# A change to a kernel

A Trainium2 kernel in raw Bass. Each change is traced through the code before it is run; then its result is given, and at the end why.

## The inputs

From the reference program:

~~~python
kernel_name = 'mk_perceiver_d1_seqx_r4_e09b77'
~~~

The reference program's inputs, by name, type and shape:

~~~text
x: float32 [16, 64, 512]
ctx_2048: float32 [16, 1601, 512]
L0_xattn_q_w: float32 [512, 512]
L0_xattn_q_b: float32 [512]
L0_xattn_k_w: float32 [512, 512]
L0_xattn_k_b: float32 [512]
L0_xattn_v_w: float32 [512, 512]
L0_xattn_v_b: float32 [512]
L0_xattn_k_img_w: float32 [512, 512]
L0_xattn_k_img_b: float32 [512]
L0_xattn_v_img_w: float32 [512, 512]
L0_xattn_v_img_b: float32 [512]
L0_xattn_o_w: float32 [512, 512]
L0_xattn_o_b: float32 [512]
L0_xattn_norm_q_w: float32 [512]
L0_xattn_norm_k_w: float32 [512]
L0_xattn_norm_k_img_w: float32 [512]
L0_attn_w_q: float32 [512, 512]
L0_attn_w_k: float32 [512, 512]
L0_attn_w_v: float32 [512, 512]
L0_attn_w_o: float32 [512, 512]
L0_ffn_SU_ug: float32 [512]
L0_ffn_SU_dp: float32 [2048]
L0_ffn_Wscale_ug: float32 [4096]
L0_ffn_Wscale_dp: float32 [512]
L0_ffn_W_up: float32 [2048, 512]
L0_ffn_W_gate: float32 [2048, 512]
L0_ffn_W_down: float32 [512, 2048]
~~~

## The kernel

This version passes the check below. Parts that the changes do not touch are left out, as marked.

~~~python
from contextlib import ExitStack
import concourse.bass as bass
from concourse import mybir
ALU = mybir.AluOpType
ACT = mybir.ActivationFunctionType
F32 = mybir.dt.float32
F32R = mybir.dt.float32r
BF16 = mybir.dt.bfloat16
AX_X = mybir.AxisListType.X
P = 128
D = 512
C = D // P
B = 16
L = 64
NT = B * L // P
T = B * L
HD = 32
NP = 8
# ... lines 19 to 21 left out
UNITS = TXT // TU + 1
TILES = 3
KEYS = TXT + IU
INTER = 2048
NF = INTER // P
RND = 12582912.0
SM_SCALE = float(HD) ** -0.5
class Count:
    def __init__(self, eng, sem):
        self.eng, self.sem, self.base, self.n = eng, sem, 0, 0
    def step(self, ins):
        ins.then_inc(self.sem, 1)
        self.n += 1
    def settle(self):
        self.eng.wait_ge(self.sem, self.base + self.n)
def wait_from(eng, sem, value):
    if isinstance(value, int) and value <= 0:
        return
    eng.wait_ge(sem, value)
def unit_shape(u):
    return (TU, TU // TILES, u * TU) if u < UNITS - 1 else (IU, IU // TILES, TXT)
def layernorm(dve, me, src, dst, stats, mv, rstd, src_done, var_done, rstd_done, dst_done=None):
# ... lines 44 to 59 left out
def build_queries(nc, io, keep):
    with ExitStack() as ctx:
        def sb(name, shape, dt=F32):
            return ctx.enter_context(nc.sbuf_tensor(name, shape, dt))
        def ps(name):
            return ctx.enter_context(nc.psum_tensor(name, [P, 512], F32))
        def sem(name):
            return ctx.enter_context(nc.semaphore(name))
        x = sb("a_x", [P, NT, D])
        raw = sb("a_raw", [P, 2, C * D])
# ... lines 70 to 72 left out
        ident = sb("a_ident", [P, P])
        stats = sb("a_stats", [P, NT, 6])
        mv = sb("a_mv", [P, NT, 2])
        rstd = sb("a_rstd", [P, NT, 2])
        mhalf = sb("a_mhalf", [P, NT])
        xnT = sb("a_xnT", [P, 2, C, P])
        q = sb("a_q", [P, NT, D])
        junk = sb("a_junk", [P, D])
# ... lines 81 to 88 stand in the diff
        raw_in = [sem("a_raw_in0"), sem("a_raw_in1")]
        hi_done, lo_done = sem("a_hi_done"), sem("a_lo_done")
        dve_self, pool_self = sem("a_dve_self"), sem("a_pool_self")
        var_done, rstd_done, xn_done = sem("a_var_done"), sem("a_rstd_done"), sem("a_xn_done")
# ... lines 93 to 99 stand in the diff
            @block.sync
            def _(sp):
                sp.dma_start(x[:], io["x"]).then_inc(x_in, 16)
                sp.dma_start(ident[:], io["ident"]).then_inc(small_in, 16)
# ... lines 104 to 112 left out
                for c in range(C):
                    for half in range(2):
                        for v in range(2):
                            sp.wait_ge(qh_done, n + 1)
# ... lines 117 to 126 stand in the diff
                me.step(pool.memset(mhalf[:], -0.5))
                me.settle()
                pool.wait_ge(var_done, 1)
                pool.tensor_tensor(rstd[:, :, 0], rstd[:, :, 1], mhalf[:], ALU.pow).then_inc(rstd_done, 1)
                for n in range(4):
                    pool.wait_ge(hi_done, n + 1)
                    pool.tensor_tensor(keep["w_lo"][:, n, :], raw[:, n % 2, :],
                                       keep["w_hi"][:, n, :].bitcast(F32), ALU.subtract).then_inc(lo_done, 1)
                pool.wait_ge(ssq_done, 1)
                pool.tensor_tensor(rq[:, :, 0], rq[:, :, 1], mhalf[:], ALU.pow).then_inc(rq_done, 1)
            @block.scalar
            def _(act):
# ... lines 139 to 149 left out
                for c in range(C):
                    for half in range(2):
                        for v in range(2):
# ... lines 153 to 162 stand in the diff
            def _(dve):
                me = Count(dve, dve_self)
                dve.wait_ge(x_in, 16)
                layernorm(dve, me, x, x, stats, mv, rstd, None, var_done, rstd_done, xn_done)
# ... lines 167 to 180 left out
                for t in range(NT):
                    dve.tensor_scalar(q[:, t, :], q[:, t, :], rq[:, t, 0:1], None, ALU.mult).then_inc(q_done, 1)
                dve.wait_ge(w_done, 1)
                n = 0
                for c in range(C):
# ... lines 186 to 193 stand in the diff
            def _(pe):
                pe.wait_ge(small_in, 48)
# ... lines 196 to 225 left out
def build_cross(nc, io, keep):
    w_hi = keep["w_hi"][:].rearrange("p w (c n) -> p w c n", c=C)
    w_lo = keep["w_lo"][:].rearrange("p w (c n) -> p w c n", c=C)
    with ExitStack() as ctx:
        def sb(name, shape, dt=F32):
            return ctx.enter_context(nc.sbuf_tensor(name, shape, dt))
        def ps(name):
            return ctx.enter_context(nc.psum_tensor(name, [P, 512], F32))
        def sem(name):
            return ctx.enter_context(nc.semaphore(name))
        raw = sb("b_raw", [P, C * TU])
        hi = [sb("b_hi0", [P, C * TU], F32R), sb("b_hi1", [P, C * TU], F32R)]
        lo = [sb("b_lo0", [P, C * TU], F32R), sb("b_lo1", [P, C * TU], F32R)]
# ... lines 239 to 251 left out
        ident = sb("b_ident", [P, P])
        ones = sb("b_ones", [P, P])
# ... lines 254 to 257 left out
        mhalf = sb("b_mhalf", [P, TILES])
# ... lines 259 to 268 left out
        o_ps = ps("b_o")
        const_in, ctx_in, q_in, o_out = sem("b_const_in"), sem("b_ctx_in"), sem("b_q_in"), sem("b_o_out")
        hi_done, lo_done, zeroed = sem("b_hi_done"), sem("b_lo_done"), sem("b_zeroed")
# ... lines 272 to 274 left out
        v_mm, v_done, s_mm, s_done = sem("b_v_mm"), sem("b_v_done"), sem("b_s_mm"), sem("b_s_done")
# ... lines 276 to 279 left out
        dve_self, pool_self = sem("b_dve_self"), sem("b_pool_self")
        TT = (UNITS - 1) * TILES
        GROUPS = [(p, t0, 4) for p in range(NP) for t0 in range(0, TT, 4)] + [(p, TT, TILES) for p in range(NP)]
        NG = len(GROUPS)
# ... lines 284 to 286 left out
        LATE = NP - C
        def copied(eng, b, n):
            if n in by_act:
                eng.wait_ge(pta_done, len(by_act) * b + by_act.index(n) + 1)
            else:
                eng.wait_ge(ptv_done, len(by_dve) * b + by_dve.index(n) + 1)
# ... lines 293 to 295 left out
        with nc.Block() as block:
# ... lines 297 to 314 left out
                def step(b, last=False):
                    for u in range(2, UNITS):
                        load(b, u)
                    if not last:
                        load(b + 1, 0)
                    load_q(b, 1)
                    if not last:
                        load(b + 1, 1)
                        load_q(b + 1, 0)
                    sp.wait_ge(oT_done, b + 1)
                    sp.nop(nofuse=True)
                    sp.dma_start(keep["o_spill"][:, :, bass.ds(b * L, L)],
                                 oT[:].rearrange("p (c n) -> p c n", c=C)).then_inc(o_out, 16)
# ... lines 328 to 337 left out
            def _(pool):
# ... lines 339 to 341 left out
                pool.memset(mhalf[:], -0.5).then_inc(zeroed, 1)
                pool.wait_ge(zeroed, 4)
# ... lines 344 to 353 stand in the diff
                def step(b, bb, last=False):
                    for u in range(UNITS):
                        g = UNITS * b + u
                        n, m, _ = unit_shape(u)
                        if u + 1 < UNITS:
                            split(b, u + 1, (UNITS * bb + u + 1) % 2)
                        elif not last:
                            split(b + 1, 0, (UNITS * bb + u + 1) % 2)
                        pool.wait_ge(sq_done, C * g + 2)
                        wait_from(pool, norm_mm, g)
                        pool.tensor_tensor(ssum[:, 0:n], sq[:, 0, 0:n], sq[:, 1, 0:n], ALU.add).then_inc(pool_self, 1)
                        for oc in (2, 3):
                            pool.wait_ge(pool_self, 3 * g + oc - 1)
                            pool.wait_ge(sq_done, C * g + oc + 1)
                            ins = pool.tensor_tensor(ssum[:, 0:n], ssum[:, 0:n], sq[:, oc % 2, 0:n], ALU.add)
                            ins.then_inc(pool_self, 1)
                        if u == 0 and not (isinstance(b, int) and b == 0):
                            scale_img(b - 1)
                        pool.wait_ge(ms_done, g + 1)
                        pool.tensor_tensor(ms[0:m, 1, :], ms[0:m, 0, :], mhalf[0:m, :], ALU.pow).then_inc(r_done, 1)
                def scale_img(b):
                    pool.wait_ge(ratio_done, b + 1)
                    pool.wait_ge(eimg_done, NP * (b + 1))
                    pool.tensor_tensor(S[:, :, TXT:TXT + IMG], S[:, :, TXT:TXT + IMG],
                                       ratio[:].unsqueeze(2).broadcast_to([P, NP, IMG]), ALU.mult).then_inc(pimg_done, 1)
# ... lines 379 to 388 left out
            def _(act):
                def keys(b, u, oc):
# ... lines 391 to 395 left out
                    nc.scalar.activation(kh[:, oc, 0:n], k_ps[oc % 2][:, 0:n], ACT.Identity,
                                         bias=bias).then_inc(kh_done, 1)
                    if oc >= 2:
                        act.wait_ge(pool_self, 3 * g + 1)
                    else:
# ... lines 401 to 406 stand in the diff
                                         accum_out=sums[:, v, p:p + 1]).then_inc(eimg_done if v else etxt_done, 1)
                def finish(b):
# ... lines 409 to 411 left out
                    for n in by_act:
                        p, t0, k = GROUPS[n]
                        m = tile_shape(t0)[0]
                        act.wait_ge(pt_mm, NG * b + n + 1)
                        act.wait_ge(pv_mm, NG * b + n - 1)
                        nc.scalar.copy(pt[n % 2][0:m, 0:k, :],
                                       pt_ps[n % 4][0:m, 0:k * P].rearrange("p (k n) -> p k n", k=k)).then_inc(pta_done, 1)
# ... lines 419 to 441 stand in the diff
            @block.vector
            def _(dve):
                def keys(b, u, oc):
# ... lines 445 to 543 left out
            def _(pe):
                def keys(b, u, slot):
# ... lines 546 to 551 left out
                    pe.wait_ge(lo_done, g + 1)
                    for oc in range(C):
                        if u:
                            scores(b, u - 1, oc)
# ... lines 556 to 563 stand in the diff
                            pe.matmul(out, w_hi[:, w, c, o], h[:, c, :], start=c == 0, stop=False)
# ... lines 565 to 567 left out
                def values(b, u, slot, t):
                    g = UNITS * b + u
                    n, m, _ = unit_shape(u)
                    h = hi[slot][:, 0:C * n].rearrange("p (c n) -> p c n", c=C)
                    l = lo[slot][:, 0:C * n].rearrange("p (c n) -> p c n", c=C)
# ... lines 573 to 580 stand in the diff
                        pe.matmul(out, h[:, c, k], w_hi[:, w, c, :], start=c == 0, stop=False)
                        pe.matmul(out, h[:, c, k], w_lo[:, w, c, :], start=False, stop=False)
                        last = pe.matmul(out, l[:, c, k], w_hi[:, w, c, :], start=False, stop=c == C - 1)
                    last.then_inc(v_mm, 1)
# ... lines 585 to 667 left out
def build_self(nc, io, keep):
    with ExitStack() as ctx:
        def sb(name, shape, dt=F32):
            return ctx.enter_context(nc.sbuf_tensor(name, shape, dt))
        def ps(name):
            return ctx.enter_context(nc.psum_tensor(name, [P, 512], F32))
        def sem(name):
            return ctx.enter_context(nc.semaphore(name))
        x = keep["x"]
        attnT = sb("c_attnT", [P, C, T])
        xn = sb("c_xn", [P, NT, D])
        qT = sb("c_qT", [P, C, T])
        kT = sb("c_kT", [P, C, T])
        V = sb("c_V", [P, NT, D])
        wo = sb("c_wo", [P, C, D])
# ... lines 683 to 689 stand in the diff
        wscale = sb("c_wscale", [P, 4])
        ident = sb("c_ident", [P, P])
        identb = sb("c_identb", [P, P], BF16)
        ones = sb("c_ones", [P, P])
        mask = sb("c_mask", [P, L])
        block4 = sb("c_block4", [P, 4])
        mhalf = sb("c_mhalf", [P, NT])
        stats = sb("c_stats", [P, NT, 6])
        mv = sb("c_mv", [P, NT, 2])
        rstd = sb("c_rstd", [P, NT, 2])
# ... lines 700 to 712 left out
        t_ps = [ps("c_t0"), ps("c_t1")]
# ... lines 714 to 722 stand in the diff
        xq_done, xqT_mm, xqT_done = sem("c_xq_done"), sem("c_xqT_mm"), sem("c_xqT_done")
        diag_done, row_mm, row_done = sem("c_diag_done"), sem("c_row_mm"), sem("c_row_done")
        qk_mm, qk_done, v_mm, v_done = sem("c_qk_mm"), sem("c_qk_done"), sem("c_v_mm"), sem("c_v_done")
        qd_done, s_mm, s_done = sem("c_qd_done"), sem("c_s_mm"), sem("c_s_done")
        shift_done, exp_done, p_done = sem("c_shift_done"), sem("c_exp_done"), sem("c_p_done")
# ... lines 728 to 739 stand in the diff
                if half == 0 and t >= 1:
                    act.wait_ge(pv_mm, t)
                src = t_ps[half][:, :].rearrange("p (h n) -> p h n", h=8)
                for bb in range(2):
                    rows = slice(bb * L, (bb + 1) * L)
                    nc.scalar.copy(ptb[rows, half * 8:half * 8 + 8, bb, :], src[rows]).then_inc(pt_done, 1)
            act.wait_ge(pv_mm, t + 1)
            nc.scalar.copy(xn[:, t, :], o_ps[t % 2][:, :]).then_inc(o_done, 1)
# ... lines 748 to 778 stand in the diff
                    if t >= 1:
                        pool.wait_ge(s_mm, 2 * t)
                    for bb in range(2):
                        at = t * P + bb * L
                        pool.tensor_tensor(qd[:, bb, :, :, :].rearrange("p c e (h n) -> p c (e h) n", h=2),
                                           qT[:, :, at:at + L].unsqueeze(2).broadcast_to([P, C, 4, L]),
                                           block4[:].unsqueeze(1).unsqueeze(3).broadcast_to([P, C, 4, L]),
                                           ALU.mult).then_inc(qd_done, 1)
            @block.scalar
            def _(act):
# ... lines 789 to 798 stand in the diff
                        nc.scalar.copy(xqT[:, :, t * P:(t + 1) * P],
                                       t_ps[t % 2][:, 0:256].bitcast(BF16).rearrange("p (c n) -> p c n", c=C)
# ... lines 801 to 814 left out
            def _(dve):
# ... lines 816 to 832 left out
                dve.wait_ge(const_in, N_CONST)
                me.step(dve.tensor_tensor(vbs[:], vb[:, 0, :], vb[:, 1, :], ALU.add))
                me.settle()
# ... lines 836 to 856 stand in the diff
                for t in range(NT):
# ... lines 858 to 887 left out
                def probs(t):
                    slot = t % 2
                    s = S[:, slot, :, :, :].rearrange("p a b n -> p (a b) n")
                    dve.wait_ge(exp_done, t + 1)
                    me.step(dve.tensor_reduce(ssum[:, slot, :], s, AX_X, ALU.add))
                    me.settle()
                    me.step(dve.reciprocal(ssum[:, slot, :], ssum[:, slot, :]))
                    me.settle()
                    dve.tensor_tensor(s, s, ssum[:, slot, :].unsqueeze(2).broadcast_to([P, 2 * NP, L]),
# ... lines 897 to 905 stand in the diff
                    dve.wait_ge(y_mm, t + 1)
                    dve.scalar_tensor_tensor(out=x[:, t, :], in0=m_ps[t % 2][:, :], scalar=dq[:, t:t + 1], in1=x[:, t, :],
                                             op0=ALU.mult, op1=ALU.add).then_inc(x2_done, 1)
            @block.tensor
            def _(pe):
# ... lines 911 to 924 stand in the diff
                        pe.wait_ge(xq_done, n0 + t + 1)
# ... lines 926 to 1002 left out
def build_down(nc, io, keep):
    with ExitStack() as ctx:
        def sb(name, shape, dt=F32):
            return ctx.enter_context(nc.sbuf_tensor(name, shape, dt))
        def sem(name):
            return ctx.enter_context(nc.semaphore(name))
# ... lines 1009 to 1021 stand in the diff
                eng.wait_ge(sum_done, stage)
                eng.wait_ge(diff_done, stage)
            src, dst = wd[stage % 2], wd[(stage + 1) % 2]
# ... lines 1025 to 1029 left out
            ins.then_inc(done, 1)
        with nc.Block() as block:
            @block.sync
# ... lines 1033 to 1080 stand in the diff
        def sb(name, shape, dt=F32):
            return ctx.enter_context(nc.sbuf_tensor(name, shape, dt))
        def sem(name):
            return ctx.enter_context(nc.semaphore(name))
        x = keep["x"]
        xn = sb("z_xn", [P, NT, D])
        z_hi = sb("z_hi", [P, C, T], F32R)
        z_lo = sb("z_lo", [P, C, T], F32R)
        ident = sb("z_ident", [P, P])
# ... lines 1090 to 1092 left out
        mhalf = sb("z_mhalf", [P, NT])
        stats = sb("z_stats", [P, NT, 6])
        mv = sb("z_mv", [P, NT, 2])
        rstd = sb("z_rstd", [P, NT, 2])
        t_ps = [ctx.enter_context(nc.psum_tensor(f"z_t{i}", [P, 512], F32)) for i in range(4)]
        m_ps = [ctx.enter_context(nc.psum_tensor(f"z_m{i}", [P, 512], F32)) for i in range(4)]
        const_in, hadr_done, dve_self, zeroed = sem("z_const_in"), sem("z_hadr_done"), sem("z_dve_self"), sem("z_zeroed")
        var_done, rstd_done, xn_done = sem("z_var_done"), sem("z_rstd_done"), sem("z_xn_done")
        zT_mm, zh_done, zl_done = sem("z_zT_mm"), sem("z_zh_done"), sem("z_zl_done")
        y_mm, yh_done, yl_done = sem("z_y_mm"), sem("z_yh_done"), sem("z_yl_done")
# ... lines 1103 to 1105 left out
            def _(sp):
                for name, t in (("ident", ident), ("had", had), ("su_ug_cols", su)):
                    sp.dma_start(t[:], io[name]).then_inc(const_in, 16)
            @block.gpsimd
            def _(pool):
                pool.memset(mhalf[:], -0.5).then_inc(zeroed, 1)
                pool.wait_ge(zeroed, 1)
                pool.wait_ge(var_done, 1)
                pool.tensor_tensor(rstd[:, :, 0], rstd[:, :, 1], mhalf[:], ALU.pow).then_inc(rstd_done, 1)
            @block.scalar
            def _(act):
                act.wait_ge(const_in, 48)
                nc.scalar.copy(hadr[:], had[:]).then_inc(hadr_done, 1)
                for n, (c, half) in enumerate(GROUPS):
                    act.wait_ge(zT_mm, n + 1)
                    nc.scalar.activation(z_hi[:, c, half * 512:(half + 1) * 512], t_ps[n % 4][:, :], ACT.Copy,
                                         scale=su[:, c:c + 1]).then_inc(zh_done, 1)
                for n, (c, half) in enumerate(GROUPS):
                    act.wait_ge(y_mm, n + 1)
                    nc.scalar.copy(keep["y_hi"][:, c, half * 512:(half + 1) * 512], m_ps[n % 4][:, :]).then_inc(yh_done, 1)
# ... lines 1126 to 1161 left out
def build_ffn(nc, io, keep, out):
    HALF = T // 2
    with ExitStack() as ctx:
        def sb(name, shape, dt=F32):
            return ctx.enter_context(nc.sbuf_tensor(name, shape, dt))
        def sem(name):
            return ctx.enter_context(nc.semaphore(name))
        x, y_hi, y_lo = keep["x"], keep["y_hi"], keep["y_lo"]
        wraw = [sb(f"f_wraw{i}", [P, 2 * C * P]) for i in range(2)]
        whi = [sb(f"f_whi{i}", [P, 2, C, P], F32R) for i in range(2)]
        wlo = [sb(f"f_wlo{i}", [P, 2, C, P], F32R) for i in range(2)]
        h = sb("f_h", [P, 2, HALF])
# ... lines 1174 to 1191 stand in the diff
            act.wait_ge(h_done, n + 1)
            if half:
                act.wait_ge(y_mm, 4)
            nc.scalar.copy(h_hi[:, f, :], h[:, n % 2, :]).then_inc(hhi_done, 1)
        with nc.Block() as block:
# ... lines 1197 to 1214 stand in the diff
                for n in range(2 * NF):
                    pool.wait_ge(w_in[n % 2], 16 * (n // 2 + 1))
                    if n >= 2:
                        pool.wait_ge(u_mm, n - 1)
                    pool.tensor_copy(whi[n % 2][:].rearrange("p a c n -> p (a c n)"), wraw[n % 2][:]).then_inc(whi_done, 1)
                    pool.wait_ge(whi_done, n + 1)
                    pool.tensor_tensor(wlo[n % 2][:].rearrange("p a c n -> p (a c n)"), wraw[n % 2][:],
                                       whi[n % 2][:].rearrange("p a c n -> p (a c n)").bitcast(F32),
                                       ALU.subtract).then_inc(wlo_done, 1)
            @block.scalar
            def _(act):
                act.wait_ge(scales_done, 1)
                for half in range(2):
                    for f in range(NF):
                        n = half * NF + f
                        act.wait_ge(g_mm, n + 1)
                        if n >= 2:
# ... lines 1232 to 1243 stand in the diff
                    n = half * NF + f
# ... lines 1245 to 1249 left out
                for half in range(2):
                    for f in range(NF):
# ... lines 1252 to 1254 left out
                        dve.scalar_tensor_tensor(out=h[:, n % 2, :], in0=u_ps[n % 2][:, :], scalar=scales[:, 0, f:f + 1],
# ... lines 1256 to 1266 stand in the diff
                for half in range(2):
                    cols = slice(half * HALF, (half + 1) * HALF)
                    for f in range(NF):
                        n = half * NF + f
                        pe.wait_ge(wlo_done, n + 1)
                        for which, bank, done, mm in ((1, g_ps, gate_done, g_mm), (0, u_ps, h_done, u_mm)):
                            if n >= 2:
                                pe.wait_ge(done, n - 1)
                            for c in range(C):
                                pe.matmul(bank[n % 2][:, :], whi[n % 2][:, which, c, :], y_hi[:, c, cols], start=c == 0, stop=False)
                                pe.matmul(bank[n % 2][:, :], whi[n % 2][:, which, c, :], y_lo[:, c, cols], start=False, stop=False)
                                last = pe.matmul(bank[n % 2][:, :], wlo[n % 2][:, which, c, :], y_hi[:, c, cols],
# ... lines 1279 to 1285 stand in the diff
                            pe.wait_ge(y_done, n - 1)
                        tok = slice(t * P, (t + 1) * P)
                        for f in range(NF):
                            pe.matmul(y_ps[n % 2][:, :], h_hi[:, f, tok], wd_hi[:, f, :], start=f == 0, stop=False)
                            pe.matmul(y_ps[n % 2][:, :], h_hi[:, f, tok], wd_lo[:, f, :], start=False, stop=False)
                            last = pe.matmul(y_ps[n % 2][:, :], h_lo[:, f, tok], wd_hi[:, f, :], start=False, stop=f == NF - 1)
                        last.then_inc(y_mm, 1)
# ... lines 1293 to 1299 stand in the diff
        keep["w_hi"] = ctx.enter_context(nc.sbuf_tensor("w_hi", [P, 4, C * D], F32R))
        keep["w_lo"] = ctx.enter_context(nc.sbuf_tensor("w_lo", [P, 4, C * D], F32R))
        build_queries(nc, io, keep)
# ... lines 1303 to 1305 left out
    with ExitStack() as ctx:
        keep["x"] = ctx.enter_context(nc.sbuf_tensor("x", [P, NT, D], F32))
        build_self(nc, io, keep)
        keep["y_hi"] = ctx.enter_context(nc.sbuf_tensor("y_hi", [P, C, T], F32R))
        keep["y_lo"] = ctx.enter_context(nc.sbuf_tensor("y_lo", [P, C, T], F32R))
# ... lines 1311 to 1363 left out
    arrays, io = {}, {}
# ... lines 1365 to 1367 left out
        io[name] = nc.dram_tensor(f"in_{name}", a.shape, mybir.dt.from_np(a.dtype), kind="ExternalInput").ap()
# ... lines 1369 to 1373 left out
~~~

## The check

Each version is built for the chip and then run in the instruction-level simulator with its race detector on. The run must end, and the outputs must be finite and agree with the reference within bounds. A version can fail by a data race, a semaphore race, a deadlock, NaN or inf, wrong values, a read of memory that it has not written, or a refusal by the build. The simulator fills memory that was never written with NaN and refuses most reads of bytes that still belong to an earlier tile.

## Change 1, to the kernel above

~~~diff
--- before.py
+++ after.py
@@ -81,8 +81,8 @@
         ssq = sb("a_ssq", [P, NT])
         rq = sb("a_rq", [P, NT, 2])
         wqk = sb("a_wqk", [P, 2, C])
-        qh = sb("a_qh", [P, 2, 512], F32R)
-        ql = sb("a_ql", [P, 2, 512], F32R)
+        qh = sb("a_qh", [P, 4, 512], F32R)
+        ql = sb("a_ql", [P, 4, 512], F32R)
         t_ps = [ps("a_t0"), ps("a_t1")]
         q_ps = [ps("a_q0"), ps("a_q1")]
         x_in, small_in, wq_in = sem("a_x_in"), sem("a_small_in"), sem("a_wq_in")
@@ -93,7 +93,7 @@
         xT_mm, xT_done, q_mm = sem("a_xT_mm"), sem("a_xT_done"), sem("a_q_mm")
         ssq_done, rq_done, q_done = sem("a_ssq_done"), sem("a_rq_done"), sem("a_q_done")
         qT_mm, qh_done, ql_done = sem("a_qT_mm"), sem("a_qh_done"), sem("a_ql_done")
-        spilled = [sem("a_spilled0"), sem("a_spilled1")]
+        spilled = [sem(f"a_spilled{n}") for n in range(4)]
         w_done = sem("a_w_done")
         weights = ["k_w", "v_w", "k_img_w", "v_img_w"]
         with nc.Block() as block:
@@ -117,10 +117,10 @@
                             sp.wait_ge(ql_done, n + 1)
                             for part, src in enumerate((qh, ql)):
                                 sp.dma_start(keep["q_spill"][v, part, :, c, half * 512:(half + 1) * 512],
-                                             src[:, n % 2, :].bitcast(F32)).then_inc(spilled[n % 2], 16)
+                                             src[:, n % 4, :].bitcast(F32)).then_inc(spilled[n % 4], 16)
                             n += 1
                 for done in spilled:
-                    sp.wait_ge(done, 16 * n)
+                    sp.wait_ge(done, 8 * n)
             @block.gpsimd
             def _(pool):
                 me = Count(pool, pool_self)
@@ -153,10 +153,10 @@
                             act.wait_ge(qT_mm, n // 2 + 1)
                             if n % 2:
                                 act.wait_ge(ql_done, n)
-                            if n >= 2:
-                                act.wait_ge(spilled[n % 2], 32 * (n // 2))
-                                act.wait_ge(ql_done, n - 1)
-                            nc.scalar.activation(qh[:, n % 2, :], t_ps[(n // 2) % 2][:, :], ACT.Copy,
+                            if n >= 4:
+                                act.wait_ge(spilled[n % 4], 32 * (n // 4))
+                                act.wait_ge(ql_done, n - 3)
+                            nc.scalar.activation(qh[:, n % 4, :], t_ps[(n // 2) % 2][:, :], ACT.Copy,
                                                  scale=wqk[:, v, c:c + 1]).then_inc(qh_done, 1)
                             n += 1
             @block.vector
@@ -186,8 +186,8 @@
                     for half in range(2):
                         for v in range(2):
                             dve.wait_ge(qh_done, n + 1)
-                            dve.scalar_tensor_tensor(out=ql[:, n % 2, :], in0=t_ps[(n // 2) % 2][:, :],
-                                                     scalar=wqk[:, v, c:c + 1], in1=qh[:, n % 2, :].bitcast(F32),
+                            dve.scalar_tensor_tensor(out=ql[:, n % 4, :], in0=t_ps[(n // 2) % 2][:, :],
+                                                     scalar=wqk[:, v, c:c + 1], in1=qh[:, n % 4, :].bitcast(F32),
                                                      op0=ALU.mult, op1=ALU.subtract).then_inc(ql_done, 1)
                             n += 1
             @block.tensor
@@ -344,10 +344,6 @@
                 def split(b, u, slot):
                     g = UNITS * b + u
                     n = unit_shape(u)[0] * C
-                    pool.wait_ge(ctx_in, 16 * (g + 1))
-                    wait_from(pool, v_mm, TILES * (g - 1))
-                    pool.nop(nofuse=True)
-                    pool.tensor_copy(hi[slot][:, 0:n], raw[:, 0:n]).then_inc(hi_done, 1)
                     pool.wait_ge(hi_done, g + 1)
                     pool.tensor_tensor(lo[slot][:, 0:n], raw[:, 0:n], hi[slot][:, 0:n].bitcast(F32),
                                        ALU.subtract).then_inc(lo_done, 1)
@@ -401,6 +397,12 @@
                         wait_from(act, pool_self, 3 * g)
                     nc.scalar.activation(sq[:, oc % 2, 0:n], k_ps[oc % 2][:, 0:n], ACT.Square,
                                          bias=bias).then_inc(sq_done, 1)
+                def high(b, u, slot):
+                    g = UNITS * b + u
+                    n = unit_shape(u)[0] * C
+                    act.wait_ge(ctx_in, 16 * (g + 1))
+                    wait_from(act, v_mm, TILES * (g - 1))
+                    nc.scalar.copy(hi[slot][:, 0:n], raw[:, 0:n]).then_inc(hi_done, 1)
                 def exp(b, v, p):
                     cols = slice(0, TXT) if v == 0 else slice(TXT, TXT + IMG)
                     nc.scalar.activation(S[:, p, cols], S[:, p, cols], ACT.Exp, bias=nm[:, v, p:p + 1],
@@ -419,23 +421,31 @@
                     act.wait_ge(rs_mm, b + 1)
                     wait_from(act, oT_done, b)
                     nc.scalar.copy(rs_b[:], n_ps[:, 0:C * L]).then_inc(rs_done, 1)
-                def step(b):
+                def step(b, bb, last=False):
                     first = isinstance(b, int) and b == 0
                     for u in range(UNITS):
                         for oc in range(C):
                             keys(b, u, oc)
                             if u == 0 and not first:
-                                exp(b - 1, 0, LATE + oc) if LATE + oc < NP else None
+                                exp(b - 1, 0, LATE + oc)
+                        if u + 1 < UNITS:
+                            high(b, u + 1, (UNITS * bb + u + 1) % 2)
+                        elif not last:
+                            high(b + 1, 0, (UNITS * bb + u + 1) % 2)
                         if u == 0 and not first:
                             finish(b - 1)
                     act.wait_ge(max_done, 2 * b + 1)
                     for p in range(LATE):
                         exp(b, 0, p)
                 act.wait_ge(const_in, 80)
-                step(0)
-                step(1)
-                with act.Fori(2, B) as b:
-                    step(b)
+                high(0, 0, 0)
+                step(0, 0)
+                step(1, 1)
+                with act.Fori(1, B // 2 - 1) as i:
+                    step(2 * i, 0)
+                    step(2 * i + 1, 1)
+                step(B - 2, 0)
+                step(B - 1, 1, last=True)
                 for p in range(LATE, NP):
                     exp(B - 1, 0, p)
                 finish(B - 1)
@@ -556,8 +566,6 @@
                         elif not (isinstance(b, int) and b == 0):
                             scores(b - 1, UNITS - 1, oc)
                         wait_from(pe, kl_done, C * g + oc - 1)
-                        if u == 0 and oc < 2 and not (isinstance(b, int) and b < 2):
-                            copied(pe, b - 2, NG - 2 + oc)
                         out = k_ps[oc % 2][:, 0:n]
                         o = slice(oc * P, (oc + 1) * P)
                         for c in range(C):
@@ -573,8 +581,6 @@
                     w = 2 * (u // (UNITS - 1)) + 1
                     bank = (TILES * u + t) % 2
                     wait_from(pe, v_done, TILES * g + (0 if u == 0 and t < 2 else t - 1))
-                    if u == 0 and t < 2 and not (isinstance(b, int) and b == 0):
-                        copied(pe, b - 1, NG - 4 + t)
                     out = v_ps[bank][0:m, :]
                     k = slice(t * m, (t + 1) * m)
                     for c in range(C):
@@ -683,7 +689,7 @@
         ob_row = sb("c_ob_row", [P, D])
         vb = sb("c_vb", [P, 2, C])
         vbs = sb("c_vbs", [P, C])
-        wraw = sb("c_wraw", [P, 2, C * D])
+        wraw = sb("c_wraw", [P, 4, C * D])
         wb = sb("c_wb", [P, 4, C, D], BF16)
         asum = sb("c_asum", [P, 4])
         wmean = sb("c_wmean", [P, 4])
@@ -714,9 +720,9 @@
         m_ps = [ps("c_m0"), ps("c_m1")]
         s_ps = [ps("c_s0"), ps("c_s1")]
         o_ps = [ps("c_o0"), ps("c_o1")]
-        const_in, attn_in = sem("c_const_in"), sem("c_attn_in")
-        w_in = [sem("c_w_in0"), sem("c_w_in1")]
-        dve_self, pool_self, act_self = sem("c_dve_self"), sem("c_pool_self"), sem("c_act_self")
+        const_in, attn_in, x_in = sem("c_const_in"), sem("c_attn_in"), sem("c_x_in")
+        w_in = [sem(f"c_w_in{n}") for n in range(4)]
+        dve_self, act_self, wround_done = sem("c_dve_self"), sem("c_act_self"), sem("c_wround_done")
         abs_done, mean_mm, wscale_done, wb_done = sem("c_abs_done"), sem("c_mean_mm"), sem("c_wscale_done"), sem("c_wb_done")
         vb_done, x1_mm, x1_done = sem("c_vb_done"), sem("c_x1_mm"), sem("c_x1_done")
         zeroed, var_done, rstd_done = sem("c_zeroed"), sem("c_var_done"), sem("c_rstd_done")
@@ -728,12 +734,9 @@
         pt_mm, pt_done, pv_mm, o_done = sem("c_pt_mm"), sem("c_pt_done"), sem("c_pv_mm"), sem("c_o_done")
         y_mm, x2_done = sem("c_y_mm"), sem("c_x2_done")
         bit_weights = ["w_q", "w_k", "w_v", "w_o"]
-        CONSTS = (("ident", ident), ("ones", ones), ("mask", mask), ("v_b_cols", vb), ("o_b_row", ob_row),
-                  ("block4", block4), ("o_w", wo), ("x", x))
+        CONSTS = (("v_b_cols", vb), ("o_w", wo), ("ident", ident), ("ones", ones), ("mask", mask), ("o_b_row", ob_row),
+                  ("block4", block4))
         N_CONST = 16 * len(CONSTS)
-        def norm(pool):
-            pool.wait_ge(var_done, 1)
-            pool.tensor_tensor(rstd[:, :, 0], rstd[:, :, 1], mhalf[:], ALU.pow).then_inc(rstd_done, 1)
         def spread(act, t):
             for half in range(2):
                 act.wait_ge(pt_mm, 2 * t + half + 1)
@@ -748,31 +751,22 @@
         with nc.Block() as block:
             @block.sync
             def _(sp):
+                sp.dma_start(attnT[:], keep["o_spill"]).then_inc(attn_in, 16)
                 for name, t in CONSTS:
                     sp.dma_start(t[:], io[name]).then_inc(const_in, 16)
-                sp.dma_start(attnT[:], keep["o_spill"]).then_inc(attn_in, 16)
-                for n, name in enumerate(bit_weights):
-                    if n >= 2:
-                        sp.wait_ge(wb_done, n - 1)
-                    sp.dma_start(wraw[:, n % 2, :], io[name]).then_inc(w_in[n % 2], 16)
+                for n, name in enumerate(bit_weights[:2]):
+                    sp.dma_start(wraw[:, n, :], io[name]).then_inc(w_in[n], 16)
+                sp.dma_start(x[:], io["x"]).then_inc(x_in, 16)
+                for n, name in enumerate(bit_weights[2:], 2):
+                    sp.dma_start(wraw[:, n, :], io[name]).then_inc(w_in[n], 16)
             @block.gpsimd
             def _(pool):
-                me = Count(pool, pool_self)
                 pool.memset(mhalf[:], -0.5).then_inc(zeroed, 1)
                 pool.memset(ptb[:], 0.0).then_inc(zeroed, 1)
                 pool.wait_ge(zeroed, 2)
                 pool.wait_ge(const_in, N_CONST)
-                for n in range(4):
-                    pool.wait_ge(wscale_done, n // 2 + 1)
-                    w = wraw[:, n % 2, :]
-                    me.step(pool.tensor_scalar(w, w, wscale[:, n:n + 1], RND, ALU.mult, ALU.add))
-                    me.settle()
-                    me.step(pool.tensor_scalar(w, w, RND, 1.0, ALU.subtract, ALU.min))
-                    me.settle()
-                    pool.tensor_scalar(wb[:, n, :, :].rearrange("p c n -> p (c n)"), w, -1.0, None,
-                                       ALU.max).then_inc(wb_done, 1)
-                    if n == 0:
-                        norm(pool)
+                pool.wait_ge(var_done, 1)
+                pool.tensor_tensor(rstd[:, :, 0], rstd[:, :, 1], mhalf[:], ALU.pow).then_inc(rstd_done, 1)
                 for t in range(NT):
                     if t == 0:
                         pool.wait_ge(qk_done, 4 * C)
@@ -789,10 +783,14 @@
                 act.wait_ge(const_in, N_CONST)
                 nc.scalar.copy(identb[:], ident[:]).then_inc(act_self, 1)
                 for n in range(4):
-                    act.wait_ge(w_in[n % 2], 16 * (n // 2 + 1))
+                    act.wait_ge(w_in[n], 16)
                     free = xn[:, 4 * n:4 * n + 4, :] if n < 2 else kT[:, 2 * n - 4:2 * n - 2, :]
-                    junk = free.rearrange("p t n -> p (t n)")
-                    nc.scalar.activation(junk, wraw[:, n % 2, :], ACT.Abs, accum_out=asum[:, n:n + 1]).then_inc(abs_done, 1)
+                    nc.scalar.activation(free.rearrange("p t n -> p (t n)"), wraw[:, n, :], ACT.Abs,
+                                         accum_out=asum[:, n:n + 1]).then_inc(abs_done, 1)
+                for n in range(4):
+                    act.wait_ge(wscale_done, n // 2 + 1)
+                    nc.scalar.activation(wraw[:, n, :], wraw[:, n, :], ACT.Copy, scale=wscale[:, n:n + 1],
+                                         bias=RND).then_inc(wround_done, 1)
                 def transposed(n0):
                     for t in range(NT):
                         act.wait_ge(xqT_mm, n0 + t + 1)
@@ -836,21 +834,28 @@
                 dve.wait_ge(attn_in, 16)
                 for c in range(C):
                     dve.tensor_scalar(attnT[:, c, :], attnT[:, c, :], vbs[:, c:c + 1], None, ALU.add).then_inc(vb_done, 1)
-                for t in range(NT):
-                    me.step(dve.tensor_tensor(x[:, t, :], x[:, t, :], ob_row[:], ALU.add))
-                me.settle()
-                for t in range(NT):
-                    dve.wait_ge(x1_mm, t + 1)
-                    dve.tensor_tensor(x[:, t, :], m_ps[t % 2][:, :], x[:, t, :], ALU.add).then_inc(x1_done, 1)
                 for half in range(2):
                     dve.wait_ge(mean_mm, half + 1)
                     ws = slice(2 * half, 2 * half + 2)
                     me.step(dve.tensor_scalar(wmean[:, ws], o_ps[half][:, 0:2], 1.0 / (D * D), 1e-5, ALU.mult, ALU.max))
                     me.settle()
                     dve.reciprocal(wscale[:, ws], wmean[:, ws]).then_inc(wscale_done, 1)
-                    if half == 0:
-                        layernorm(dve, me, x, xn, stats, mv, rstd, x1_done, var_done, rstd_done)
+                dve.wait_ge(x_in, 16)
+                for t in range(NT):
+                    me.step(dve.tensor_tensor(x[:, t, :], x[:, t, :], ob_row[:], ALU.add))
+                me.settle()
+                for t in range(NT):
+                    dve.wait_ge(x1_mm, t + 1)
+                    dve.tensor_tensor(x[:, t, :], m_ps[t % 2][:, :], x[:, t, :], ALU.add).then_inc(x1_done, 1)
+                    if t % 2:
+                        n = t // 2
+                        dve.wait_ge(wround_done, n + 1)
+                        me.step(dve.tensor_scalar(wraw[:, n, :], wraw[:, n, :], RND, 1.0, ALU.subtract, ALU.min))
                         me.settle()
+                        dve.tensor_scalar(wb[:, n, :, :].rearrange("p c n -> p (c n)"), wraw[:, n, :], -1.0, None,
+                                          ALU.max).then_inc(wb_done, 1)
+                layernorm(dve, me, x, xn, stats, mv, rstd, x1_done, var_done, rstd_done)
+                me.settle()
                 me.step(dve.scalar_tensor_tensor(out=qk_scale[:], in0=wmean[:, 0:1], scalar=SM_SCALE, in1=wmean[:, 1:2],
                                                  op0=ALU.mult, op1=ALU.mult))
                 quantise(xn, 2)
@@ -897,9 +902,7 @@
                                       ALU.mult).then_inc(p_done, 1)
                 for t in range(NT):
                     scores(t)
-                    if t >= 1:
-                        probs(t - 1)
-                probs(NT - 1)
+                    probs(t)
                 dve.wait_ge(o_done, NT)
                 quantise(xn, 3)
                 for t in range(NT):
@@ -911,14 +914,16 @@
                 pe.wait_ge(const_in, N_CONST)
                 pe.wait_ge(vb_done, C)
                 for t in range(NT):
+                    if t in (2, 4):
+                        half = t // 2 - 1
+                        pe.wait_ge(abs_done, 2 * half + 2)
+                        pe.matmul(o_ps[half][:, 0:2], ones[:], asum[:, 2 * half:2 * half + 2], start=True,
+                                  stop=True).then_inc(mean_mm, 1)
                     if t >= 2:
                         pe.wait_ge(x1_done, t - 1)
                     for c in range(C):
                         last = pe.matmul(m_ps[t % 2][:, :], attnT[:, c, t * P:(t + 1) * P], wo[:, c, :], start=c == 0, stop=c == C - 1)
                     last.then_inc(x1_mm, 1)
-                for half in range(2):
-                    pe.wait_ge(abs_done, 2 * half + 2)
-                    pe.matmul(o_ps[half][:, 0:2], ones[:], asum[:, 2 * half:2 * half + 2], start=True, stop=True).then_inc(mean_mm, 1)
                 def turn(n0):
                     pe.wait_ge(act_self, 1)
                     for t in range(NT):
@@ -1009,13 +1014,12 @@
         wd = [sb("h_wd0", [P, NF, D]), sb("h_wd1", [P, NF, D])]
         had = sb("h_had", [P, 2, P])
         sud = sb("h_sud", [P, NF])
-        hi = [sb("h_hi0", [P, D], F32R), sb("h_hi1", [P, D], F32R)]
-        lo = [sb("h_lo0", [P, D], F32R), sb("h_lo1", [P, D], F32R)]
+        wt = sb("h_wt", [P, NF, D])
+        wsd = sb("h_wsd", [P, D])
         m_ps = [ctx.enter_context(nc.psum_tensor(f"h_m{i}", [P, 512], F32)) for i in range(2)]
         const_in, wd_in, sud_done = sem("h_const_in"), sem("h_wd_in"), sem("h_sud_done")
         sum_done, diff_done = sem("h_sum_done"), sem("h_diff_done")
-        wd_mm, hi_done, lo_done = sem("h_wd_mm"), sem("h_hi_done"), sem("h_lo_done")
-        spilled = [sem("h_spilled0"), sem("h_spilled1")]
+        wd_mm, wt_done, spilled = sem("h_wd_mm"), sem("h_wt_done"), sem("h_spilled")
         STAGES = NF.bit_length() - 1
         def butterfly(eng, stage, op, done):
             if stage:
@@ -1033,48 +1037,37 @@
             def _(sp):
                 sp.dma_start(had[:], io["had"]).then_inc(const_in, 16)
                 sp.dma_start(sud[:], io["su_dp_cols"]).then_inc(const_in, 16)
+                sp.dma_start(wsd[:], io["ws_dp_row"]).then_inc(const_in, 16)
                 sp.dma_start(wd[0][:], io["w_down"]).then_inc(wd_in, 16)
-                for f in range(NF):
-                    sp.wait_ge(hi_done, f + 1)
-                    sp.wait_ge(lo_done, f + 1)
-                    for part, src in enumerate((hi, lo)):
-                        sp.dma_start(keep["wd_spill"][part, :, f, :], src[f % 2][:].bitcast(F32)).then_inc(spilled[f % 2], 16)
-                for done in spilled:
-                    sp.wait_ge(done, 16 * NF)
+                for f in range(0, NF, 4):
+                    sp.wait_ge(wt_done, f + 4)
+                    sp.dma_start(keep["wd_spill"][:, f:f + 4, :], wt[:, f:f + 4, :]).then_inc(spilled, 16)
+                sp.wait_ge(spilled, 16 * (NF // 4))
             @block.gpsimd
             def _(pool):
                 pool.wait_ge(wd_in, 16)
                 for s in range(STAGES):
                     butterfly(pool, s, ALU.subtract, diff_done)
-            @block.scalar
-            def _(act):
-                act.wait_ge(sud_done, 1)
-                for f in range(NF):
-                    act.wait_ge(wd_mm, f + 1)
-                    if f >= 2:
-                        act.wait_ge(spilled[f % 2], 32 * (f // 2))
-                        act.wait_ge(lo_done, f - 1)
-                    nc.scalar.activation(hi[f % 2][:], m_ps[f % 2][:, :], ACT.Copy, scale=sud[:, f:f + 1]).then_inc(hi_done, 1)
             @block.vector
             def _(dve):
-                dve.wait_ge(const_in, 32)
+                dve.wait_ge(const_in, 48)
                 dve.tensor_scalar(sud[:], sud[:], float(INTER) ** -0.5, None, ALU.mult).then_inc(sud_done, 1)
                 dve.wait_ge(wd_in, 16)
                 for s in range(STAGES):
                     butterfly(dve, s, ALU.add, sum_done)
                 dve.wait_ge(sud_done, 1)
                 for f in range(NF):
-                    dve.wait_ge(hi_done, f + 1)
-                    dve.scalar_tensor_tensor(out=lo[f % 2][:], in0=m_ps[f % 2][:, :], scalar=sud[:, f:f + 1],
-                                             in1=hi[f % 2][:].bitcast(F32), op0=ALU.mult, op1=ALU.subtract).then_inc(lo_done, 1)
+                    dve.wait_ge(wd_mm, f + 1)
+                    dve.scalar_tensor_tensor(out=wt[:, f, :], in0=m_ps[f % 2][:, :], scalar=sud[:, f:f + 1], in1=wsd[:],
+                                             op0=ALU.mult, op1=ALU.mult).then_inc(wt_done, 1)
             @block.tensor
             def _(pe):
-                pe.wait_ge(const_in, 32)
+                pe.wait_ge(const_in, 48)
                 pe.wait_ge(sum_done, STAGES)
                 pe.wait_ge(diff_done, STAGES)
                 for f in range(NF):
                     if f >= 2:
-                        pe.wait_ge(lo_done, f - 1)
+                        pe.wait_ge(wt_done, f - 1)
                     pe.matmul(m_ps[f % 2][:, :], had[:, 0, :], wd[STAGES % 2][:, f, :], start=True, stop=True).then_inc(wd_mm, 1)
 def build_transform(nc, io, keep):
     with ExitStack() as ctx:
@@ -1174,18 +1167,19 @@
         h_hi = sb("f_h_hi", [P, NF, HALF], F32R)
         h_lo = sb("f_h_lo", [P, NF, HALF], F32R)
         scales = sb("f_scales", [P, 2, NF])
-        wsd = sb("f_wsd", [P, D])
         g_ps = [ctx.enter_context(nc.psum_tensor(f"f_g{i}", [P, 512], F32)) for i in range(2)]
         u_ps = [ctx.enter_context(nc.psum_tensor(f"f_u{i}", [P, 512], F32)) for i in range(2)]
         y_ps = [ctx.enter_context(nc.psum_tensor(f"f_y{i}", [P, 512], F32)) for i in range(2)]
         wd_hi = sb("f_wd_hi", [P, NF, D], F32R)
         wd_lo = sb("f_wd_lo", [P, NF, D], F32R)
+        wdraw = sb("f_wdraw", [P, D])
         wd_in = sem("f_wd_in")
+        wdhi_done, wdlo_done = sem("f_wdhi_done"), sem("f_wdlo_done")
         const_in, scales_done = sem("f_const_in"), sem("f_scales_done")
         w_in = [sem("f_w_in0"), sem("f_w_in1")]
         whi_done, wlo_done, g_mm, u_mm = sem("f_whi_done"), sem("f_wlo_done"), sem("f_g_mm"), sem("f_u_mm")
         gate_done, h_done, hhi_done, hlo_done = sem("f_gate_done"), sem("f_h_done"), sem("f_hhi_done"), sem("f_hlo_done")
-        y_mm, dve_self, y_done, stored = sem("f_y_mm"), sem("f_dve_self"), sem("f_y_done"), sem("f_stored")
+        y_mm, y_done, stored = sem("f_y_mm"), sem("f_y_done"), sem("f_stored")
         out_t = out.rearrange("b l d -> (b l) d").rearrange("(t p) d -> p t d", p=P)
         def high(act, half, f):
             n = half * NF + f
@@ -1197,18 +1191,21 @@
             @block.sync
             def _(sp):
                 sp.dma_start(scales[:], io["ws_ug_cols"]).then_inc(const_in, 16)
-                sp.dma_start(wsd[:], io["ws_dp_row"]).then_inc(const_in, 16)
-                for part, dst in enumerate((wd_hi, wd_lo)):
-                    sp.dma_start(dst[:].bitcast(F32), keep["wd_spill"][part]).then_inc(wd_in, 16)
-                for half in range(2):
-                    for f in range(NF):
-                        n = half * NF + f
-                        if n >= 2:
-                            sp.wait_ge(wlo_done, n - 1)
-                        sp.dma_start(wraw[n % 2][:], io["w_up_gate"][f]).then_inc(w_in[n % 2], 16)
-                    for t in range(4 * half, 4 * half + 4):
-                        sp.wait_ge(y_done, t + 1)
-                        sp.dma_start(out_t[:, t, :], x[:, t, :]).then_inc(stored, 16)
+                for n in range(2 * NF):
+                    if n >= 2:
+                        sp.wait_ge(wlo_done, n - 1)
+                    sp.dma_start(wraw[n % 2][:], io["w_up_gate"][n % NF]).then_inc(w_in[n % 2], 16)
+                    if n < NF:
+                        if n >= 1:
+                            sp.wait_ge(wdlo_done, n)
+                        sp.dma_start(wdraw[:], keep["wd_spill"][:, n, :]).then_inc(wd_in, 16)
+                    if n == NF + 2:
+                        for t in range(4):
+                            sp.wait_ge(y_done, t + 1)
+                            sp.dma_start(out_t[:, t, :], x[:, t, :]).then_inc(stored, 16)
+                for t in range(4, NT):
+                    sp.wait_ge(y_done, t + 1)
+                    sp.dma_start(out_t[:, t, :], x[:, t, :]).then_inc(stored, 16)
                 sp.wait_ge(stored, 16 * NT)
             @block.gpsimd
             def _(pool):
@@ -1232,12 +1229,15 @@
                             act.wait_ge(hlo_done, n - 1)
                         nc.scalar.activation(h[:, n % 2, :], g_ps[n % 2][:, :], ACT.Silu, scale=scales[:, 1, f:f + 1]
                                              ).then_inc(gate_done, 1)
-                        if n >= 1 and f >= 1:
+                        if f >= 1:
                             high(act, half, f - 1)
+                        if half == 0:
+                            act.wait_ge(wd_in, 16 * (f + 1))
+                            nc.scalar.copy(wd_hi[:, f, :], wdraw[:]).then_inc(wdhi_done, 1)
                     high(act, half, NF - 1)
             @block.vector
             def _(dve):
-                dve.wait_ge(const_in, 32)
+                dve.wait_ge(const_in, 16)
                 dve.tensor_scalar(scales[:], scales[:], float(D) ** -0.5, None, ALU.mult).then_inc(scales_done, 1)
                 dve.wait_ge(scales_done, 1)
                 def low(half, f):
@@ -1256,11 +1256,13 @@
                                                  in1=h[:, n % 2, :], op0=ALU.mult, op1=ALU.mult).then_inc(h_done, 1)
                         if f >= 1:
                             low(half, f - 1)
+                        if half == 0:
+                            dve.wait_ge(wdhi_done, f + 1)
+                            dve.tensor_tensor(wd_lo[:, f, :], wdraw[:], wd_hi[:, f, :].bitcast(F32),
+                                              ALU.subtract).then_inc(wdlo_done, 1)
                     low(half, NF - 1)
                     for t in range(4 * half, 4 * half + 4):
                         dve.wait_ge(y_mm, t + 1)
-                        dve.tensor_tensor(y_ps[t % 2][:, :], y_ps[t % 2][:, :], wsd[:], ALU.mult).then_inc(dve_self, 1)
-                        dve.wait_ge(dve_self, t + 1)
                         dve.tensor_tensor(x[:, t, :], y_ps[t % 2][:, :], x[:, t, :], ALU.add).then_inc(y_done, 1)
             @block.tensor
             def _(pe):
@@ -1279,7 +1281,7 @@
                                                  start=False, stop=c == C - 1)
                             last.then_inc(mm, 1)
                     pe.wait_ge(hlo_done, (half + 1) * NF)
-                    pe.wait_ge(wd_in, 32)
+                    pe.wait_ge(wdlo_done, NF)
                     for t in range(4):
                         n = 4 * half + t
                         if n >= 2:
@@ -1293,7 +1295,7 @@
 def build(nc, io, out, until=None):
     def dram(name, shape):
         return nc.dram_tensor(name, shape, F32, kind="Internal").ap()
-    keep = {"q_spill": dram("q_spill", [2, 2, P, C, T]), "wd_spill": dram("wd_spill", [2, P, NF, D]),
+    keep = {"q_spill": dram("q_spill", [2, 2, P, C, T]), "wd_spill": dram("wd_spill", [P, NF, D]),
             "o_spill": out if until == "cross" else dram("o_spill", [P, C, T])}
     build_down(nc, io, keep)
     with ExitStack() as ctx:
~~~

### Trace

1. Inventory in diff order.
 - Queries: `qh`, `ql` grow from 2 to 4 slots, with four `spilled` semaphores and new wait values.
 - Cross, pool: `split` loses its waits on `ctx_in` and `v_mm` and its `hi` copy.
 - Cross, scalar: new `high`; `step(b, bb, last)` calls it; the loop is unrolled by two.
 - Cross, tensor: two `copied` waits go, over `k_ps` and `v_ps`.
 - Self: `wraw` has 4 slots, `x_in` is new, rounding is split between scalar and vector, `probs(t)` follows `scores(t)`, and the mean matmuls move to t = 2 and 4.
 - Down: `wt` replaces `hi`/`lo`, `wsd` is folded in, and there is one spill semaphore.
 - Ffn: `wdraw` is streamed and split by scalar and vector; the store order changes.
 - `wd_spill` loses its part axis.

2. Queries. Trips run n = 0..15. At n = 4, slot 0, `act.wait_ge(spilled[n % 4], 32 * (n // 4))` asks 32: the two DMAs of n = 0. At n = 9, slot 1, it asks 64: n = 1 and n = 5. At n = 15 it asks 96. Each slot ends at 4 × 32 = 128, and `8 * n` with n = 16 is 128. Is an intermediate value ambiguous? The DMAs of n = 4 need `qh_done` 5, which follows the wait for 32, so only n = 0's increments can be counted. `ql_done >= n - 3` at n = 4 is 1, the vector read of slot 0. The vector engine writes `ql[:, n % 4, :]` only after `qh_done >= n + 1`, so it inherits the spill wait. This place holds.

3. Down. `wt_done` rises 16 times. The tensor engine at f = 2 waits `wt_done >= 1`, the read of bank 0. The spill at f = 0 waits for 4, and the final one for 16. The final wait is 16 × 4 = 64 for four DMAs. `wsd` is the third constant and `const_in` is awaited at 48. The operand in PSUM is a single one (`m_ps`), with `wsd` in SBUF, so it is legal. `wt` is 16 × 512 × 4 = 32 KiB beside 64 KiB for `wd`, under 208 KiB.

4. Cross, who produces `hi_done` now. Pool's `split` starts with `pool.wait_ge(hi_done, g + 1)`. The only increment is in `high`, on the scalar queue: `nc.scalar.copy(hi[slot][:, 0:n], raw[:, 0:n]).then_inc(hi_done, 1)`. Slot hazards first: `high` for g waits `v_mm >= TILES * (g - 1)`, covering the values of g - 2 that read that slot, and those follow `lo_done`, so Pool's read of the old `hi` is over. Pool's own write of `lo` inherits this through `hi_done`. The memory side is ordered.

5. Does moving the copy make a cycle between scalar and Pool? Scalar program, start of `b = 0`: `high(0, 0, 0)` brings `hi_done` to 1. Then `step(0, 0)`, u = 0, g = 0 runs `for oc in range(C): keys(b, u, oc)` with oc = 0..3, and only after that loop `high(b, u + 1, ...)`, which would bring `hi_done` to 2.
 Inside `keys`: `if oc >= 2: act.wait_ge(pool_self, 3 * g + 1)`. With g = 0 and oc = 2 that is `pool_self >= 1`.

6. Pool program for the same trip, which the diff leaves alone: in `step`, u = 0, `if u + 1 < UNITS: split(b, u + 1, (UNITS * bb + u + 1) % 2)` comes first. For u + 1 = 1 its g is 1, so it waits `hi_done >= 2`. Only after it do `pool.wait_ge(sq_done, C * g + 2)` and the first `pool.tensor_tensor(ssum..., ALU.add).then_inc(pool_self, 1)` run.
 So scalar at oc = 2 needs `pool_self` 1; Pool's first add sits behind `hi_done` 2; `hi_done` 2 is issued by scalar after oc = 3. Each queue is in order: the Trainium skill (PSUM, engine versus sequencer instructions) calls the ScalarE, VectorE and GpSimdE queues strict FIFO, so neither stream can pass its blocked wait.

7. Can another increment release it? Could `pool_self` start above 0 from setup? The waits of the passing code fix its base: after the first add of g the second waits `3 * g + oc - 1`, which at g = 0, oc = 2 is 1, three steps per g. An extra earlier increment would undo that count. The printed memset increments `zeroed`, not `pool_self`. Could `hi_done` come from elsewhere? Its old producer in `split` is deleted and no other printed line increments it. Before the change Pool made its own `hi` copy ahead of the adds, depending only on `ctx_in` and `v_mm`, so no cycle existed. Now there is one, at the first unit of the first batch, whatever the timing.

8. Removed `copied` waits. Transposes of b - 1 share the `pt_ps` banks with `k_ps`/`v_ps`, as the indices NG - 2 and NG - 4 suggest. The matmuls that consume `pt` have to wait for the same copies, so the waits may be redundant; the placement of that tensor code is left out. In any event this matters only at b >= 1, after the stall.

9. Self. `wraw` is 32 KiB; the printed buffers do not give a total. Scalar waits `w_in[n] >= 16`, one DMA per semaphore. Rounding at n waits `wscale_done`; vector waits `wround_done >= n + 1` at odd t. `wscale_done` 2 needs `mean_mm` 2, issued before t = 4, where the tensor engine already needs only `x1_done` 2 at t = 3. Vector waits for both means before its first `x1_done`, though: `x1_done` 1 is needed by the tensor engine at t = 2, and at t = 3 `x1_done` 2, while the second mean comes at t = 4. `dve.wait_ge(mean_mm, 2)` stands before any `x1_done`, and the tensor engine stops at t = 2 on `x1_done >= 1`. That is a second cycle, in a later phase.

10. Ffn, briefly. `wdraw` at n waits `wdlo_done >= n`, scalar waits `wd_in` 16(f + 1), and vector waits `wdhi_done`. At n = NF + 2 the SP store waits on `y_done`, fed by loads already issued. Nothing there comes before the earlier stalls.

11. Weighing: down and queries run to their ends with ordered accesses. Cross stalls at g = 0 on every schedule, with scalar on `pool_self >= 1` and Pool on `hi_done >= 2`; the self phase holds another cycle. No race or bad read is certain ahead of these. The forecast is a deadlock.

Verdict before the run: it deadlocks (chance of passing: 3 in 100).

### Result

The version deadlocked.

~~~text
DeadlockException: Deadlock detected!
simulate(): machine quiescent with 47 timeline(s) still parked — deadlock:
  core 0 I-1523: parked on SemWait { wait: SyncWait { sync_type: semaphore, id: 170, ant_name: Some("b_pool_self"), wait_mode: sem_ge_imm, wait_value: Some(1), wait_reg: None }, receive_overhead_ns: 8 }
  core 0 I-2930: parked on SemWait { wait: SyncWait { sync_type: semaphore, id: 143, ant_name: Some("b_sq_done"), wait_mode: sem_ge_imm, wait_value: Some(3), wait_reg: None }, receive_overhead_ns: 7 }
  core 0 I-4219: parked on SemWait { wait: SyncWait { sync_type: semaphore, id: 170, ant_name: Some("b_pool_self"), wait_mode: sem_ge_imm, wait_value: Some(3), wait_reg: None }, receive_overhead_ns: 29 }
[cut]
~~~

## Trying a fix

Steps 5 to 7 found it: `b_pool_self` 1 is scalar's wait at g = 0, oc = 2. The waits for `b_sq_done` 3 and `b_pool_self` 3 are likely followers; Pool's `hi_done` 2 is not in the cut message. Step 9's `mean_mm` cycle is mended too.

~~~diff
--- before.py
+++ after.py
@@ -384,5 +384,5 @@
             @block.scalar
             def _(act):
-                def keys(b, u, oc):
+                def keys(b, u, oc, ahead=None):
                     g = UNITS * b + u
                     n = unit_shape(u)[0]
@@ -393,4 +393,6 @@
                                          bias=bias).then_inc(kh_done, 1)
                     if oc >= 2:
+                        if ahead:
+                            high(*ahead)
                         act.wait_ge(pool_self, 3 * g + 1)
                     else:
@@ -425,12 +427,13 @@
                     first = isinstance(b, int) and b == 0
                     for u in range(UNITS):
+                        ahead = None
+                        if u + 1 < UNITS:
+                            ahead = (b, u + 1, (UNITS * bb + u + 1) % 2)
+                        elif not last:
+                            ahead = (b + 1, 0, (UNITS * bb + u + 1) % 2)
                         for oc in range(C):
-                            keys(b, u, oc)
+                            keys(b, u, oc, ahead if oc == 2 else None)
                             if u == 0 and not first:
                                 exp(b - 1, 0, LATE + oc)
-                        if u + 1 < UNITS:
-                            high(b, u + 1, (UNITS * bb + u + 1) % 2)
-                        elif not last:
-                            high(b + 1, 0, (UNITS * bb + u + 1) % 2)
                         if u == 0 and not first:
                             finish(b - 1)
@@ -915,6 +918,6 @@
                 pe.wait_ge(vb_done, C)
                 for t in range(NT):
-                    if t in (2, 4):
-                        half = t // 2 - 1
+                    if t in (1, 2):
+                        half = t - 1
                         pe.wait_ge(abs_done, 2 * half + 2)
                         pe.matmul(o_ps[half][:, 0:2], ones[:], asum[:, 2 * half:2 * half + 2], start=True,
~~~

Scalar now issues the next unit's `high` before its first wait for Pool's adds. In the passing kernel those adds already followed the same `ctx_in` and `v_mm` waits, so no wait is new to the Square. Both mean matmuls precede the first `x1_done` wait. Buffers and counts are unchanged. The risks are the removed `copied` waits, the left-out self code behind `probs(t)`, and the values after the fused rounding; they keep the odds below certainty. Chance of passing: 77 in 100.

The patched version passed the check.

The run confirms that both printed cycles are gone: the patch cures the fault. Neither hunk was tested alone, and the patched version was not run on a chip. "its first wait for Pool's adds" is false from g = 1: `wait_from(act, pool_self, 3 * g)` comes earlier, so `high` precedes only the first wait for that unit's own adds. The next `hi` copy now precedes two Squares, and the second mean no longer waits for `x1_done`. The concern over `probs(t)` rested on left-out lines.

## Why change 1 failed

The rule comes from the code: each engine's program passes its waits in order, so an increment that stands behind a wait cannot help to satisfy that wait. Before the change Pool made the `hi` copy itself, ahead of its adds, and needed nothing from the later `keys`. In the self phase, the old vector code raised `x1_done` before it waited for `mean_mm`.

The Trainium skill's debugging page names unsatisfiable semaphore waits as a cause of hangs, so a chip would hang too (not run).

The trace in hindsight. The forecast was right. Steps 5 and 6 decided it. The message names no engine, but its parked wait for `b_pool_self` 1 fits scalar's wait at oc = 2; the Pool half rests on the code. Step 7's doubt about a `pool_self` starting above 0 is settled, since a wait for 1 is still parked. Step 8 rested on left-out lines; the patched version leaves the removed `copied` waits out and passes, which settles that doubt for the simulator only. Step 9's second cycle is real in the code, though the failing run stopped before it. The patched version moves both mean matmuls ahead of the tensor engine's first `x1_done` wait and ran to its end, so it cannot have this cycle.

To carry over. When a producer moves to another engine, write both engines' programs in order and check that no wait ahead of the consumer's next increment needs work that the new producer issues only after waiting for that increment. Check the first trip with real counts, especially where a prefetch for the next unit stands before the current unit's work.
